# A change to a kernel

A Trainium2 kernel in raw Bass. Each change is traced through the code before it is run; then its result is given, and at the end why.

## The inputs

The reference program's inputs, by name, type and shape:

~~~text
x: float32 [128, 64, 128]
ctx_1024: float32 [128, 64, 128]
L0_xattn_Wq: float32 [128, 128]
L0_xattn_bq: float32 [128]
L0_xattn_Wk: float32 [128, 128]
L0_xattn_bk: float32 [128]
L0_xattn_Wv: float32 [128, 128]
L0_xattn_bv: float32 [128]
L0_xattn_Wo: float32 [128, 128]
L0_xattn_bo: float32 [128]
L0_ffn_weight: float32 [128, 128]
L0_ffn_bias: float32 [128]
L0_ffn_so_conv_w: float32 [32, 4]
L0_ffn_so_conv_b: float32 [32]
L0_ffn_so_gamma: float32 [32]
L0_ffn_so_beta: float32 [32]
L0_ffn_so_lin_w: float32 [128, 32]
L0_ffn_so_lin_b: float32 [128]
L0_ffn_si_conv_w: float32 [32, 4]
L0_ffn_si_conv_b: float32 [32]
L0_ffn_si_gamma: float32 [32]
L0_ffn_si_beta: float32 [32]
L0_ffn_si_lin_w: float32 [128, 32]
L0_ffn_si_lin_b: float32 [128]
~~~

## The kernel

This version passes the check below. Parts that the changes do not touch are left out, as marked.

~~~python
from contextlib import ExitStack
import numpy as np
import concourse.bass as bass
from concourse import mybir
F32 = mybir.dt.float32
BF16 = mybir.dt.bfloat16
ALU = mybir.AluOpType
ACT = mybir.ActivationFunctionType
AX = mybir.AxisListType
BATCH, SEQ, DIM, HEADS = 128, 64, 128, 16
DH = DIM // HEADS
PAIRS = 4
GROUPS = BATCH // (2 * PAIRS)
TILES = GROUPS * PAIRS
GTOK = PAIRS * 2 * SEQ
HALF = PAIRS * SEQ
PARTS = 3
RUNS = (3, 2, 1)
ROWS = sum(RUNS) * DH
STRIDE = 4
MROWS = 2 * ROWS
KROWS = MROWS + 4
VW = DH + 1
GATES = DIM // 4
TOPK = 32
LN_EPS = 1e-5
BN_EPS = 1e-5
# ... lines 28 to 30 left out
STACKS = 3
CTX_RING = 4
# ... lines 33 to 38 left out
def wait(eng, sem, value):
    if value > 0:
        eng.wait_ge(sem, value)
def build(nc, x, ctxT, wq, wk, wv, wo, bqk, bv, bo, bf, ffn_w, conv, gate_cols, lin_w, ident, minus_rows, ones_row, out):
    with ExitStack() as ctx:
        def sb(name, shape, dt=F32):
            return ctx.enter_context(nc.sbuf_tensor(name, shape, dt))
        def ps(name, shape, dt=F32):
            return ctx.enter_context(nc.psum_tensor(name, shape, dt))
        def sem(name):
            return ctx.enter_context(nc.semaphore(name))
        xr = sb("xr", [128, TILES, DIM])
        x2n = [sb(f"x2n{s}", [128, PAIRS, DIM]) for s in range(2)]
        gates = sb("gates", [2 * GATES + 1, TILES * 128])
        qst = [sb(f"qst{s}", [128, HEADS, HALF], BF16) for s in range(STACKS)]
        kst = [sb(f"kst{s}", [128, HEADS, PAIRS, 2, SEQ], BF16) for s in range(STACKS)]
        cT = [sb(f"cT{s}", [128, PAIRS, 2 * SEQ]) for s in range(CTX_RING)]
        xn = [sb(f"xn{s}", [128, PAIRS, DIM]) for s in range(2)]
        xnT = sb("xnT", [128, 2, PAIRS, SEQ])
        q32 = sb("q32", [128, GTOK])
        k32 = sb("k32", [128, GTOK])
        q_rest = sb("q_rest", [128, GTOK])
        k_rest = sb("k_rest", [128, GTOK])
        q_parts = sb("q_parts", [128, PARTS, GTOK], BF16)
        k_parts = sb("k_parts", [128, PARTS, GTOK], BF16)
        vx = [sb(f"vx{s}", [128, PAIRS, HEADS, 2 * VW]) for s in range(2)]
        pT = sb("pT", [128, PT_RING, HEADS // 2, SEQ])
        attn = sb("attn", [128, 2, 2, DIM])
        attnT = sb("attnT", [128, 2, 2, 2 * SEQ])
        den = sb("den", [128, 2, HEADS, 2])
        x2T = sb("x2T", [128, GTOK])
        m32 = sb("m32", [128, 2, 2, HEADS])
        m_parts = sb("m_parts", [128, 2, 2, 2, HEADS], BF16)
        mT = sb("mT", [64, 2, 128], BF16)
        st1 = sb("st1", [128, PAIRS, 6])
# ... lines 74 to 81 stand in the diff
        nm2 = sb("nm2", [128, TILES])
        gate_st = sb("gate_st", [2 * GATES, GROUPS, 6])
        gate_ag = sb("gate_ag", [2 * GATES, 2])
        gate_ab = sb("gate_ab", [2 * GATES, 4])
        idf = sb("idf", [128, 128])
        idb = sb("idb", [128, 128], BF16)
        wq_sb = sb("wq_sb", [128, DIM])
        wk_sb = sb("wk_sb", [128, DIM])
        wv_sb = sb("wv_sb", [128, DIM])
        wo_sb = sb("wo_sb", [128, DIM])
        wf_sb = sb("wf_sb", [128, DIM])
        conv_sb = sb("conv_sb", [128, 2 * GATES])
        lin_sb = sb("lin_sb", [2 * GATES + 1, 2 * DIM])
        bqk_sb = sb("bqk_sb", [128, 2])
        bv_wide = sb("bv_wide", [128, 128])
        bo_row = sb("bo_row", [128, DIM])
        bf_row = sb("bf_row", [128, DIM])
        gcol = sb("gcol", [2 * GATES, 3])
        half_neg = sb("half_neg", [128, PAIRS])
        nothing = sb("nothing", [128, 2])
        picked, expd, gated_x, full_s, y_sb = [], [], [], [], []
        for s in range(2):
            room = kst[s][:, :, :, :, :].bitcast(F32).rearrange("r h p a m -> r (h p a m)")
            picked.append(room[:, 0:1024].rearrange("p (t c) -> p t c", t=PAIRS))
            expd.append(room[:, 1024:2048].rearrange("p (t c) -> p t c", t=PAIRS))
# ... lines 107 to 109 left out
        q_scratch = [nc.dram_tensor(f"q_scratch{s}", (2, PARTS, 128, HALF), BF16).ap() for s in range(2)]
        k_scratch = [nc.dram_tensor(f"k_scratch{s}", (2, PARTS, 128, HALF), BF16).ap() for s in range(2)]
        xsT = q32
# ... lines 113 to 115 left out
        neg_max = [sb(f"neg_max{s}", [128, 2 * PAIRS]) for s in range(2)]
        sums = [sb(f"sums{s}", [128, 2 * PAIRS]) for s in range(2)]
        rsum = [sb(f"rsum{s}", [128, 2 * PAIRS]) for s in range(2)]
        ps_turn = ps("ps_turn", [128, GTOK])
        ps_proj = ps("ps_proj", [128, GTOK])
        ps_row = [ps(f"ps_row{i}", [128, 4, 2, SEQ]) for i in range(2)]
        ps_col = [ps(f"ps_col{i}", [128, HEADS // 2, SEQ]) for i in range(2)]
        ps_pv = ps("ps_pv", [128, 512])
        ps_mix = ps("ps_mix", [128, 512])
        ps_logits = [[b[:, :, :, :].rearrange("q h a t -> q (h a t)").rearrange("q (t c) -> q t c", t=2) for b in ps_row],
                     [b[:, :, :].rearrange("q h t -> q (h t)").rearrange("q (t c) -> q t c", t=2) for b in ps_col]]
        pv_flat = ps_pv[:, 0:HEADS * 2 * VW]
        pv_view = pv_flat.rearrange("q (h a v) -> q h a v", a=2, v=VW)
        id_in, qk_in, rest_in, rows_in = sem("id_in"), sem("qk_in"), sem("rest_in"), sem("rows_in")
        x_in = [sem(f"x_in{s}") for s in range(4)]
        ctx_in = [sem(f"ctx_in{s}") for s in range(CTX_RING)]
        q_moved = [sem(f"q_moved{s}") for s in range(STACKS)]
        k_moved = [sem(f"k_moved{s}") for s in range(STACKS)]
        q_out = [sem(f"q_out{s}") for s in range(2)]
        k_out = [sem(f"k_out{s}") for s in range(2)]
        m_moved = [[sem(f"m_moved{h}{s}") for s in range(STACKS)] for h in range(2)]
        pe_xT, pe_q, pe_k, pe_v = sem("pe_xT"), sem("pe_q"), sem("pe_k"), sem("pe_v")
        pe_row, pe_col, pe_pv = sem("pe_row"), sem("pe_col"), sem("pe_pv")
        pe_mT, pe_attnT, pe_out = sem("pe_mT"), sem("pe_attnT"), sem("pe_out")
        pe_x2T, pe_conv, pe_bias = sem("pe_x2T"), sem("pe_conv"), sem("pe_bias")
        act_ln1, act_xT, act_q, act_k, act_v = (sem(f"act_{n}") for n in ("ln1", "xT", "q", "k", "v"))
        act_mT, act_exp, act_attnT = sem("act_mT"), sem("act_exp"), sem("act_attnT")
        act_ln2, act_x2T, act_conv, act_gelu = (sem(f"act_{n}") for n in ("ln2", "x2T", "conv", "gelu"))
        dve_st1, dve_ag1, dve_st2, dve_ag2 = (sem(f"dve_{n}") for n in ("st1", "ag1", "st2", "ag2"))
# ... lines 145 to 157 stand in the diff
        def there(g):
            return 0 <= g < GROUPS
        def tile(tensor, g):
            return tensor[:, PAIRS * g:PAIRS * (g + 1), :]
        def upto(n):
            return min(n, GROUPS)
        def slot(g):
            return g % STACKS
        def uses(g):
            return g // STACKS + 1
        block = ctx.enter_context(nc.Block())
        @block.sync
        def _(sp):
            def load_x(g):
                if g >= 4:
                    wait(sp, dve_ag1, g - 3)
                sp.dma_start(tile(xr, g), tile(x, g)).then_inc(x_in[g % 4], 16)
            def load_ctx(g):
                wait(sp, pe_v, g - CTX_RING + 1)
# ... lines 177 to 202 stand in the diff
                    sp.dma_start(scratch[s][a].rearrange("n c t -> c n t"),
                                 parts[:, :, a * HALF:(a + 1) * HALF]).then_inc(done[s], 16)
# ... lines 205 to 210 stand in the diff
                        src = scratch[s][a, first:first + n].rearrange("n (i h) t -> (n i) (h t)", h=HEADS)
                        rows = spread(a, n)
                        dst = (kst[d][rows, :, :, a, :].rearrange("r h p m -> r (h p) m") if to_keys
                               else qst[d][rows, :, :].rearrange("r h t -> r (h t)"))
                        if to_keys:
                            src = src.rearrange("r (x m) -> r x m", m=SEQ)
                        sp.dma_start(dst, src).then_inc(moved[d], 16)
            for t in range(FIRST, LAST + 1):
                if there(t + 1):
                    wait(sp, act_mT, 2 * t)
# ... lines 221 to 235 stand in the diff
        @block.tensor
        def _(pe):
            def k_cols(s, rows, h, p):
                return kst[s][0:rows, h, p, :, :].rearrange("r a m -> r (a m)")
            def key_side(g, hp, j):
                s = slot(g)
                if j == 0:
                    wait(pe, m_moved[hp][s], 16 * uses(g))
                if g < STACKS and hp == 0 and j == 0:
                    pe.wait_ge(rows_in, 16 * STACKS)
                for pp in range(2):
                    p = 2 * hp + pp
                    wait(pe, act_exp, 8 * g + 4 * hp + 2 * j + pp - 1)
                    for hh in range(HEADS // 2):
                        h = j * (HEADS // 2) + hh
                        mm = pe.matmul(ps_col[pp][:, hh, :], k_cols(s, KROWS, h, p),
                                       qst[s][0:KROWS, h, p * SEQ:(p + 1) * SEQ], start=True, stop=True)
                    mm.then_inc(pe_col, 1)
            def values(g, hp, j):
# ... lines 255 to 260 left out
                for hh in range(HEADS // 2):
                    h = j * (HEADS // 2) + hh
                    for pp in range(2):
                        mm = pe.matmul(pv_flat[pp * SEQ:(pp + 1) * SEQ, h * 2 * VW:(h + 1) * 2 * VW],
                                       pT[:, 2 * j + pp, hh, :], vx[s][:, 2 * hp + pp, h, :], start=True, stop=True)
                mm.then_inc(pe_pv, 1)
            def turn_attn(g, hp):
# ... lines 268 to 272 left out
                for a in range(2):
                    mm = pe.transpose(ps_mix[:, a * 128:(a + 1) * 128], attn[:, hp, a, :], idf[:, :])
# ... lines 275 to 400 left out
            def logits(g):
                s = g % 2
                wait(pe, act_gelu, g + 1)
                if g == 0:
                    pe.wait_ge(dve_max, 8 * GROUPS)
                    pe.wait_ge(act_exp, 8 * GROUPS)
                for p in range(PAIRS):
                    if p % 2 == 0:
                        wait(pe, a2_exp, 2 * (g - 2) + p // 2 + 1)
                        wait(pe, d2_rep, 8 * (g - 2) + p // 2 + 1)
                    cols = slice((PAIRS * g + p) * 128, (PAIRS * g + p + 1) * 128)
                    mm = pe.matmul(ps_logits[s][p // 2][:, p % 2, :], gates[:, cols], lin_sb[:, :], start=True, stop=True)
                    if p % 2 == 1:
                        mm.then_inc(p2_lin, 1)
            for t in range(-1, GROUPS + 1):
                if there(t + 1):
                    logits(t + 1)
                if there(t):
                    wait(pe, a2_x2T, t)
                    wait(pe, a2_x2, t + 1)
                    for p in range(PAIRS):
                        mm = pe.transpose(ps_turn[:, p * 128:(p + 1) * 128], x2n[t % 2][:, p, :], idf[:, :])
                    mm.then_inc(p2_x2T, 1)
                    wait(pe, a2_x2T, t + 1)
                    wait(pe, a2_full, t)
                    for p in range(PAIRS):
                        mm = pe.matmul(ps_proj[:, p * DIM:(p + 1) * DIM], x2T[:, p * 128:(p + 1) * 128], wf_sb[:, :],
                                       start=True, stop=True)
# ... lines 429 to 447 stand in the diff
                wait(act, pe_col, 8 * g + b + 1)
                wait(act, pe_pv, 4 * g + (b - PT_RING) // 2 + 1)
                act.activation(pT[:, b % PT_RING, :, :], ps_col[b % 2][:, :, :], ACT.Exp, scale=SCALE).then_inc(act_exp, 1)
            def norm(g, dst, rs, nm, first):
                for p in range(PAIRS):
                    n = first + p
                    ins = act.activation(dst[:, p, :], xr[:, PAIRS * g + p, :], ACT.Identity, bias=nm[:, n:n + 1], scale=rs[:, n:n + 1])
# ... lines 455 to 461 stand in the diff
            def queries_out(g):
                wait(act, pe_q, g + 1)
                wait(act, dve_split, 4 * g)
                act.activation(q32[:, :], ps_proj[:, :], ACT.Identity, bias=bqk_sb[:, 0:1]).then_inc(act_q, 1)
            def values_out(g):
# ... lines 467 to 469 left out
                if g == 0:
                    act.wait_ge(dve_frame, 4)
                for half in range(2):
                    rows = slice(half * SEQ, (half + 1) * SEQ)
                    ins = act.activation(vx[s][rows, :, :, half * VW:half * VW + DH],
                                         ps_proj[rows, :].rearrange("k (p h i) -> k p h i", p=PAIRS, i=DH), ACT.Copy)
                ins.then_inc(act_v, 1)
            def max_out(g, hp):
                wait(act, pe_mT, 2 * g + hp + 1)
                if g >= 1:
                    wait(act, m_moved[hp][slot(g - 1)], 16 * uses(g - 1))
                act.activation(mT[:, hp, :], ps_mix[0:64, 0:64].bitcast(BF16), ACT.Copy).then_inc(act_mT, 1)
                wait(act, pe_col, 8 * (g - STACKS + 1))
                wait(act, act_mT, 2 * g + hp + 1)
                act.dma_start(qst[slot(g)][MROWS:KROWS, :, hp * 128:(hp + 1) * 128],
                              mT[:, hp, :]).then_inc(m_moved[hp][slot(g)], 16)
            def attn_out(g, hp):
# ... lines 487 to 492 stand in the diff
                c, d, e, n, q = there(t), there(t - 1), there(t - 2), there(t + 3), there(t + 2)
                if d:
                    exp_half(t - 1, 0)
                    exp_half(t - 1, 1)
                    max_out(t - 1, 1)
                if q and t > FIRST + 1:
                    keys_out(t + 2)
                if d:
                    exp_half(t - 1, 2)
                    exp_half(t - 1, 3)
# ... lines 503 to 509 stand in the diff
                    attn_out(t - 1, 0)
                    exp_half(t - 1, 4)
                    exp_half(t - 1, 5)
                if c:
                    max_out(t, 0)
                if e:
                    wait(act, pe_x2T, t - 1)
                    wait(act, pe_conv, t - 2)
                    act.activation(x2T[:, :], ps_turn[:, :], ACT.Copy).then_inc(act_x2T, 1)
                if c:
                    values_out(t)
                if d:
# ... lines 522 to 528 stand in the diff
                    if t == 2:
                        act.wait_ge(rest_in, 16 * RESTS)
                    wait(act, pe_conv, t - 1)
                    g0 = (t - 2) * GTOK
                    act.activation(gates[0:2 * GATES, g0:g0 + GTOK], ps_proj[0:2 * GATES, :], ACT.Identity,
                                   bias=gcol[:, 0:1]).then_inc(act_conv, 1)
                if n:
                    wait(act, pe_xT, t + 4)
                    wait(act, pe_q, t + 3)
                    act.activation(xnT[:, :, :, :], ps_turn[:, :].rearrange("c (p a s) -> c a p s", a=2, s=SEQ),
                                   ACT.Copy).then_inc(act_xT, 1)
                if d:
                    attn_out(t - 1, 1)
            def again(g):
                wait(act, pe_x2T, GROUPS)
# ... lines 544 to 569 stand in the diff
                    wait(act, p2_full, t)
                    act.activation(x2T[:, :], ps_turn[:, :], ACT.Copy).then_inc(a2_x2T, 1)
                    wait(act, g2_sum, 4 * (t - 2) + 1)
                    wait(act, d2_rsum, t - 1)
                    for p in range(PAIRS):
                        if p % 2 == 0:
                            wait(act, g2_neg, 2 * t + p // 2 + 1)
                            wait(act, d2_rep, 8 * t + p // 2 + 1)
                        for gate in range(2):
                            n = 2 * p + gate
                            ins = act.activation(expd[s][:, p, gate * DIM:(gate + 1) * DIM],
                                                 ps_logits[s][p // 2][:, p % 2, gate * DIM:(gate + 1) * DIM], ACT.Exp,
# ... lines 582 to 588 stand in the diff
                    act.activation(xsT[:, :], ps_pv[:, :], ACT.Copy).then_inc(a2_xsT, 1)
                    wait(act, p2_yin, t)
                    wait(act, g2_sum, 4 * (t - 1))
                    for p in range(PAIRS):
# ... lines 593 to 598 stand in the diff
                    s = t % 2
                    wait(act, p2_full, t + 1)
                    wait(act, d2_rsum, t + 1)
                    for p in range(PAIRS):
                        ins = act.activation(full_s[s][:, p, :], ps_proj[:, p * DIM:(p + 1) * DIM], ACT.Copy,
                                             scale=rsum[s][:, 2 * p:2 * p + 1])
                    ins.then_inc(a2_full, 1)
        @block.vector
        def _(dve):
            def stats(g, st, ag, st_sem, ag_sem, used, used_count):
                wait(dve, ag_sem, g)
                for p in range(PAIRS):
                    ins = dve.bn_stats(st[:, p, :], xr[:, PAIRS * g + p, :])
                ins.then_inc(st_sem, 1)
                wait(dve, used, used_count)
                wait(dve, st_sem, g + 1)
                for p in range(PAIRS):
                    ins = dve.bn_aggr(ag[:, p, :], st[:, p, :])
                ins.then_inc(ag_sem, 1)
# ... lines 618 to 624 left out
            def max_parts(g, hp):
# ... lines 626 to 629 left out
                dve.tensor_tensor(m_parts[:, hp, :, 1, :], m32[:, hp, :, :], m_parts[:, hp, :, 0, :],
                                  ALU.subtract).then_inc(dve_m, 1)
            def normalise(g, hp):
                wait(dve, pe_pv, 4 * g + 2 * hp + 2)
                wait(dve, dve_attn, 2 * (g - 1) + hp + 1)
                dve.reciprocal(den[:, hp, :, :], pv_view[:, :, :, DH]).then_inc(dve_den, 1)
                wait(dve, pe_attnT, 2 * (g - 1) + hp + 1)
                wait(dve, dve_den, 2 * g + hp + 1)
                for a in range(2):
                    ins = dve.tensor_tensor(attn[:, hp, a, :].rearrange("q (h i) -> q h i", i=DH), pv_view[:, :, a, 0:DH],
                                            den[:, hp, :, a].unsqueeze(2).broadcast_to([128, HEADS, DH]), ALU.mult)
                ins.then_inc(dve_attn, 1)
            def residual(g, hp):
                wait(dve, pe_out, 2 * g + hp + 1)
                wait(dve, gp_xb, g + 1)
                part = xr[:, PAIRS * g + 2 * hp:PAIRS * g + 2 * hp + 2, :]
                dve.tensor_tensor(part, part, ps_mix[:, 0:2 * DIM].rearrange("q (p c) -> q p c", p=2), ALU.add).then_inc(dve_x1, 1)
            def split_queries(g):
                wait(dve, act_q, g + 1)
                if g >= 1:
                    wait(dve, q_out[(g - 1) % 2], WRITES * ((g - 1) // 2 + 1))
                wait(dve, dve_split, 4 * g)
                dve.tensor_copy(q_parts[:, 0, :], q32[:, :]).then_inc(dve_split, 1)
                wait(dve, dve_split, 4 * g + 1)
                dve.tensor_tensor(q_rest[:, :], q32[:, :], q_parts[:, 0, :], ALU.subtract).then_inc(dve_split, 1)
                wait(dve, dve_split, 4 * g + 2)
# ... lines 656 to 664 stand in the diff
                    wait(dve, act_conv, g + 1)
                    dve.bn_stats(gate_st[:, g, :], gates[0:2 * GATES, g * GTOK:(g + 1) * GTOK]).then_inc(dve_gate, 1)
                if t == 0:
                    dve.tensor_copy(idb[:, :], idf[:, :]).then_inc(dve_idb, 1)
                    dve.wait_ge(pe_bias, 1)
                    dve.wait_ge(rest_in, 16 * RESTS)
                    dve.tensor_tensor(bo_row[:, :], bo_row[:, :], ps_mix[:, 0:DIM], ALU.add).then_inc(dve_bias, 1)
                if there(t):
                    row_max(t, 0)
# ... lines 674 to 694 stand in the diff
                    normalise(t - 1, 0)
                if there(t):
                    row_max(t, 3)
                    max_parts(t, 0)
                    row_max(t, 4)
                if there(t - 1):
# ... lines 701 to 706 stand in the diff
                    normalise(t - 1, 1)
                if there(t):
                    row_max(t, 6)
                    row_max(t, 7)
# ... lines 711 to 716 stand in the diff
                s = g % 2
# ... lines 718 to 729 stand in the diff
                        ins.then_inc(d2_max, 1)
                    for half in range(2):
# ... lines 732 to 738 stand in the diff
                        ins.then_inc(d2_rep, 1)
                    if rnd == (3 if g == 0 else 2):
# ... lines 741 to 759 stand in the diff
                wait(pool, act_ln1, g + 1)
                pool.tensor_tensor(tile(xr, g), tile(xr, g), bo_row[:, :].unsqueeze(1).broadcast_to([128, PAIRS, DIM]),
                                   ALU.add).then_inc(gp_xb, 1)
            def split_keys(g):
# ... lines 764 to 801 stand in the diff
                    wait(pool, a2_left, t - 1)
                    for half in range(2):
# ... lines 804 to 810 stand in the diff
                                       ALU.subtract).then_inc(g2_gate, 1)
                    wait(pool, g2_gate, g + 1)
                    wait(pool, a2_x2, g + 1)
                    pool.tensor_tensor(gated_x[s][:, :, :], expd[s][:, :, DIM:2 * DIM], x2n[s][:, :, :],
                                       ALU.mult).then_inc(g2_xs, 1)
                    wait(pool, a2_full, g + 1)
                    wait(pool, out_done[s], 16 * (g // 2))
                    pool.tensor_tensor(y_sb[s][:, :, :], expd[s][:, :, 0:DIM], full_s[s][:, :, :], ALU.mult).then_inc(g2_sum, 1)
                    wait(pool, g2_sum, 4 * g + 1)
                    pool.tensor_tensor(y_sb[s][:, :, :], y_sb[s][:, :, :], tile(xr, g), ALU.add).then_inc(g2_sum, 1)
                    wait(pool, g2_sum, 4 * g + 2)
                    pool.tensor_tensor(y_sb[s][:, :, :], y_sb[s][:, :, :],
                                       bf_row[:, :].unsqueeze(1).broadcast_to([128, PAIRS, DIM]), ALU.add).then_inc(g2_sum, 1)
                    wait(pool, g2_sum, 4 * g + 3)
                    wait(pool, a2_yin, g + 1)
                    pool.tensor_tensor(y_sb[s][:, :, :], y_sb[s][:, :, :], yin[:, :, :], ALU.add).then_inc(g2_sum, 1)
_INPUTS = ("x", "ctxT", "wq", "wk", "wv", "wo", "bqk", "bv", "bo", "bf", "ffn_w", "conv", "gate_cols", "lin_w",
           "ident", "minus_rows", "ones_row")
def layouts(inp):
    f = np.float32
    p = {n.replace("L0_", ""): np.asarray(v) for n, v in inp.items()}
    def by_group(a):
        return a.reshape(GROUPS, 2, PAIRS, SEQ, DIM)
    order = np.arange(DIM).reshape(HEADS, DH).T.reshape(-1)
# ... lines 835 to 870 left out
~~~

## The check

Each version is built for the chip and then run in the instruction-level simulator with its race detector on. The run must end, and the outputs must be finite and agree with the reference within bounds. A version can fail by a data race, a semaphore race, a deadlock, NaN or inf, wrong values, a read of memory that it has not written, or a refusal by the build. The simulator fills memory that was never written with NaN and refuses most reads of bytes that still belong to an earlier tile.

## Change 1, to the kernel above

~~~diff
--- before.py
+++ after.py
@@ -74,8 +74,6 @@
         st2 = sb("st2", [128, PAIRS, 6])
         ag1 = sb("ag1", [128, PAIRS, 2])
         ag2 = sb("ag2", [128, PAIRS, 2])
-        ve1 = sb("ve1", [128, PAIRS])
-        ve2 = sb("ve2", [128, PAIRS])
         rs1 = sb("rs1", [128, PAIRS])
         rs2 = sb("rs2", [128, TILES])
         nm1 = sb("nm1", [128, PAIRS])
@@ -145,13 +143,15 @@
         dve_max, dve_mhi, dve_m = sem("dve_max"), sem("dve_mhi"), sem("dve_m")
         dve_den, dve_attn, dve_x1, dve_gate = (sem(f"dve_{n}") for n in ("den", "attn", "x1", "gate"))
         dve_split, dve_bias = sem("dve_split"), sem("dve_bias")
-        dve_half, dve_idb, dve_zero, dve_frame = sem("dve_half"), sem("dve_idb"), sem("dve_zero"), sem("dve_frame")
+        dve_half, dve_idb, dve_frame = sem("dve_half"), sem("dve_idb"), sem("dve_frame")
+        dve_ksplit, dve_ab = sem("dve_ksplit"), sem("dve_ab")
         gp_rs1, gp_rs2, gp_split, gp_xb, gp_bn = (sem(f"gp_{n}") for n in ("rs1", "rs2", "split", "xb", "bn"))
         gp_zero = sem("gp_zero")
         p2_x2T, p2_lin, p2_full, p2_xsT, p2_yin = (sem(f"p2_{n}") for n in ("x2T", "lin", "full", "xsT", "yin"))
         a2_x2T, a2_exp, a2_left, a2_full, a2_xsT, a2_yin = (sem(f"a2_{n}") for n in ("x2T", "exp", "left", "full", "xsT", "yin"))
         a2_x2 = sem("a2_x2")
         d2_max, d2_rep, d2_rsum = sem("d2_max"), sem("d2_rep"), sem("d2_rsum")
+        d2_last, d2_out = sem("d2_last"), sem("d2_out")
         g2_neg, g2_gate, g2_xs, g2_sum = (sem(f"g2_{n}") for n in ("neg", "gate", "xs", "sum"))
         out_done = [sem(f"out_done{s}") for s in range(2)]
         FIRST, LAST = -3, GROUPS + 1
@@ -177,26 +177,21 @@
                 sp.dma_start(cT[g % CTX_RING][:, :, :], ctxT[:, g]).then_inc(ctx_in[g % CTX_RING], 16)
             load_x(0)
             load_ctx(0)
-            for dst, src in ((wk_sb, wk), (bqk_sb, bqk), (wq_sb, wq)):
-                sp.dma_start(dst[:, :], src).then_inc(qk_in, 16)
             sp.dma_start(idf[:, :], ident).then_inc(id_in, 16)
-            load_x(1)
-            load_ctx(1)
+            for g in (1, 2):
+                load_x(g)
+                load_ctx(g)
             for dst, src in ((wv_sb, wv), (wo_sb, wo), (bv_wide, bv), (bo_row, bo), (conv_sb, conv), (gcol, gate_cols),
                              (wf_sb, ffn_w), (lin_sb, lin_w), (bf_row, bf)):
                 sp.dma_start(dst[:, :], src).then_inc(rest_in, 16)
             sp.dma_start(gates[2 * GATES:2 * GATES + 1, :], ones_row).then_inc(rest_in, 16)
-            for s in range(STACKS):
-                if s == 1:
-                    sp.wait_ge(gp_zero, 1)
+            def write_parts(g, parts, scratch, done, moved):
+                s = g % 2
+                if parts is k_parts:
+                    wait(sp, dve_ksplit, 4)
+                    wait(sp, gp_split, 4 * g)
                 else:
-                    sp.wait_ge(dve_zero, s // 2 + 1)
-                if s == 2:
-                    load_x(2)
-                sp.dma_start(kst[s][MROWS:KROWS, :, :, :, :].rearrange("r h p a m -> r (h p a m)"), minus_rows).then_inc(rows_in, 16)
-            def write_parts(g, parts, scratch, done, moved, ready):
-                s = g % 2
-                wait(sp, ready, 4 * g + 4)
+                    wait(sp, dve_split, 4 * g + 4)
                 if g >= 2:
                     wait(sp, moved[slot(g - 2)], STACK * uses(g - 2))
                 for a in range(2):
@@ -205,6 +200,8 @@
             def stack(g, scratch, done, moved, to_keys):
                 s, d = g % 2, slot(g)
                 wait(sp, done[s], WRITES * (g // 2 + 1))
+                if g < STACKS:
+                    wait(sp, gp_zero, g + 1)
                 for a in range(2):
                     for n in RUNS:
                         first = PARTS - n if to_keys else 0
@@ -221,15 +218,23 @@
                     wait(sp, pe_col, 8 * (t - 1))
                     stack(t + 1, k_scratch, k_out, k_moved, True)
                     stack(t + 1, q_scratch, q_out, q_moved, False)
+                if t == -1:
+                    for s in range(STACKS):
+                        wait(sp, gp_zero, s + 1)
+                        sp.dma_start(kst[s][MROWS:KROWS, :, :, :, :].rearrange("r h p a m -> r (h p a m)"),
+                                     minus_rows).then_inc(rows_in, 16)
                 if 3 <= t + 5 < GROUPS:
                     load_x(t + 5)
-                if 2 <= t + 3 < GROUPS:
+                if 3 <= t + 3 < GROUPS:
                     load_ctx(t + 3)
                 if there(t + 2):
-                    write_parts(t + 2, k_parts, k_scratch, k_out, k_moved, gp_split)
-                    write_parts(t + 2, q_parts, q_scratch, q_out, q_moved, dve_split)
+                    write_parts(t + 2, k_parts, k_scratch, k_out, k_moved)
+                    write_parts(t + 2, q_parts, q_scratch, q_out, q_moved)
             for g in range(GROUPS):
-                wait(sp, g2_sum, 4 * g + 4)
+                if g < GROUPS - 1:
+                    wait(sp, g2_sum, 4 * g + 4)
+                else:
+                    sp.wait_ge(d2_out, 4)
                 sp.dma_start(tile(out, g), y_sb[g % 2][:, :, :]).then_inc(out_done[g % 2], 16)
             for s in range(2):
                 sp.wait_ge(out_done[s], 16 * GROUPS // 2)
@@ -429,19 +434,35 @@
                     mm.then_inc(p2_full, 1)
                 if there(t - 1):
                     s = (t - 1) % 2
-                    wait(pe, g2_xs, t)
-                    wait(pe, a2_xsT, t - 1)
                     if t == 1:
                         pe.wait_ge(dve_attn, 2 * GROUPS)
-                    for p in range(PAIRS):
-                        mm = pe.transpose(ps_pv[:, p * 128:(p + 1) * 128], gated_x[s][:, p, :], idf[:, :])
-                    mm.then_inc(p2_xsT, 1)
-                    wait(pe, a2_xsT, t)
-                    wait(pe, a2_yin, t - 1)
-                    for p in range(PAIRS):
-                        mm = pe.matmul(ps_mix[:, p * DIM:(p + 1) * DIM], xsT[:, p * 128:(p + 1) * 128], wf_sb[:, :],
-                                       start=True, stop=True)
-                    mm.then_inc(p2_yin, 1)
+                    wait(pe, a2_xsT, t - 1)
+                    if t < GROUPS:
+                        wait(pe, g2_xs, t)
+                        for p in range(PAIRS):
+                            mm = pe.transpose(ps_pv[:, p * 128:(p + 1) * 128], gated_x[s][:, p, :], idf[:, :])
+                        mm.then_inc(p2_xsT, 1)
+                        wait(pe, a2_xsT, t)
+                        wait(pe, a2_yin, t - 1)
+                        for p in range(PAIRS):
+                            mm = pe.matmul(ps_mix[:, p * DIM:(p + 1) * DIM], xsT[:, p * 128:(p + 1) * 128], wf_sb[:, :],
+                                           start=True, stop=True)
+                        mm.then_inc(p2_yin, 1)
+                    else:
+                        pe.wait_ge(d2_last, 2)
+                        pe.wait_ge(a2_x2T, GROUPS)
+                        pe.wait_ge(a2_full, GROUPS)
+                        pe.wait_ge(a2_yin, GROUPS - 1)
+                        for half, bank in enumerate((ps_pv, ps_turn)):
+                            for p in range(2 * half, 2 * half + 2):
+                                mm = pe.transpose(bank[:, p * 128:(p + 1) * 128], gated_x[s][:, p, :], idf[:, :])
+                            mm.then_inc(p2_xsT, 1)
+                        for half, bank in enumerate((ps_mix, ps_proj)):
+                            pe.wait_ge(a2_xsT, GROUPS + half)
+                            for p in range(2 * half, 2 * half + 2):
+                                mm = pe.matmul(bank[:, p * DIM:(p + 1) * DIM], xsT[:, p * 128:(p + 1) * 128], wf_sb[:, :],
+                                               start=True, stop=True)
+                            mm.then_inc(p2_yin, 1)
         @block.scalar
         def _(act):
             def exp_half(g, b):
@@ -455,7 +476,8 @@
                 return ins
             def keys_out(g):
                 wait(act, pe_k, g + 1)
-                wait(act, gp_split, 4 * g)
+                wait(act, dve_ksplit, 4 * min(g, 1))
+                wait(act, gp_split, 4 * (g - 1))
                 act.activation(k32[:, :].rearrange("c (a p m) -> c p a m", a=2, p=PAIRS),
                                ps_proj[:, :].rearrange("c (p a m) -> c p a m", a=2, p=PAIRS), ACT.Identity,
                                bias=bqk_sb[:, 1:2]).then_inc(act_k, 1)
@@ -487,6 +509,10 @@
                 wait(act, pe_attnT, 2 * g + hp + 1)
                 act.activation(attnT[:, hp, :, :].rearrange("d p (a s) -> d a p s", a=2),
                                ps_mix[:, 0:256].rearrange("d (a p s) -> d a p s", a=2, p=2), ACT.Copy).then_inc(act_attnT, 1)
+            for dst, src in ((wk_sb, wk), (bqk_sb, bqk), (wq_sb, wq)):
+                act.dma_start(dst[:, :], src).then_inc(qk_in, 16)
+            act.wait_ge(dve_half, 2)
+            act.activation(nothing[:, 1:2], nothing[:, 0:1], ACT.Identity)
             act.wait_ge(qk_in, 48)
             keys_out(0)
             for t in range(FIRST, LAST + 1):
@@ -503,7 +529,7 @@
                 if q:
                     queries_out(t + 2)
                 if e:
-                    wait(act, gp_rs2, 4 * (t - 2) + 4)
+                    wait(act, gp_rs2, 2 * (t - 2) + 2)
                     wait(act, pe_x2T, t - 3)
                     norm(t - 2, x2n[t % 2], rs2, nm2, PAIRS * (t - 2)).then_inc(act_ln2, 1)
                 if d:
@@ -522,7 +548,7 @@
                     exp_half(t - 1, 6)
                     exp_half(t - 1, 7)
                 if n:
-                    wait(act, gp_rs1, 4 * (t + 3) + 4)
+                    wait(act, gp_rs1, 2 * (t + 3) + 2)
                     wait(act, pe_xT, t + 2)
                     norm(t + 3, xn[(t + 3) % 2], rs1, nm1, 0).then_inc(act_ln1, 1)
                 if e:
@@ -544,26 +570,35 @@
                 wait(act, p2_x2T, g - 1)
                 wait(act, g2_xs, g - 1)
                 norm(g, x2n[g % 2], rs2, nm2, PAIRS * g).then_inc(a2_x2, 1)
-            again(0)
-            again(1)
-            act.wait_ge(dve_half, 2)
             act.activation(nothing[:, 1:2], nothing[:, 0:1], ACT.Gelu)
             act.wait_ge(act_conv, GROUPS)
-            act.wait_ge(gp_bn, 5)
+            act.wait_ge(dve_ab, 3)
             for g in range(GROUPS):
                 part = gates[0:2 * GATES, g * GTOK:(g + 1) * GTOK]
                 act.activation(part, part, ACT.Gelu, bias=gate_ab[:, 3:4], scale=gate_ab[:, 2:3]).then_inc(act_gelu, 1)
+                if g == 0:
+                    again(0)
+                    again(1)
             for t in range(-1, GROUPS + 1):
                 if there(t - 1):
                     s = (t - 1) % 2
-                    for p in range(PAIRS):
-                        if p % 2 == 0:
-                            wait(act, d2_rep, 8 * (t - 1) + 7 + p // 2)
-                        for gate in range(2):
-                            part = picked[s][:, p, gate * DIM:(gate + 1) * DIM]
-                            n = 2 * p + gate
-                            ins = act.activation(part, part, ACT.Exp, bias=neg_max[s][:, n:n + 1])
-                    ins.then_inc(a2_left, 1)
+                    def left(p, gate):
+                        part = picked[s][:, p, gate * DIM:(gate + 1) * DIM]
+                        n = 2 * p + gate
+                        return act.activation(part, part, ACT.Exp, bias=neg_max[s][:, n:n + 1])
+                    if t < GROUPS:
+                        for p in range(PAIRS):
+                            if p % 2 == 0:
+                                wait(act, d2_rep, 8 * (t - 1) + 7 + p // 2)
+                            for gate in range(2):
+                                ins = left(p, gate)
+                        ins.then_inc(a2_left, 1)
+                    else:
+                        for gate in (1, 0):
+                            wait(act, d2_rep, 8 * GROUPS - gate)
+                            for p in range(PAIRS):
+                                ins = left(p, gate)
+                            ins.then_inc(a2_left, 1)
                 if there(t):
                     s = t % 2
                     wait(act, p2_x2T, t + 1)
@@ -582,7 +617,7 @@
                                                  bias=neg_max[s][:, n:n + 1], accum_out=sums[s][:, n:n + 1])
                         if p % 2 == 1:
                             ins.then_inc(a2_exp, 1)
-                if there(t - 1):
+                if there(t - 1) and t < GROUPS:
                     s = (t - 1) % 2
                     wait(act, p2_xsT, t)
                     wait(act, p2_yin, t - 1)
@@ -593,6 +628,12 @@
                         ins = act.activation(yin[:, p, :], ps_mix[:, p * DIM:(p + 1) * DIM], ACT.Copy,
                                              scale=rsum[s][:, 2 * p + 1:2 * p + 2])
                     ins.then_inc(a2_yin, 1)
+                if t == GROUPS:
+                    wait(act, p2_yin, GROUPS - 1)
+                    for half, bank in enumerate((ps_pv, ps_turn)):
+                        cols = slice(half * 256, half * 256 + 256)
+                        wait(act, p2_xsT, GROUPS + half)
+                        act.activation(xsT[:, cols], bank[:, cols], ACT.Copy).then_inc(a2_xsT, 1)
                 if t >= 1 and there(t + 1):
                     again(t + 1)
                 if there(t):
@@ -656,9 +697,17 @@
                 dve.tensor_copy(q_parts[:, 1, :], q_rest[:, :]).then_inc(dve_split, 1)
                 wait(dve, dve_split, 4 * g + 3)
                 dve.tensor_tensor(q_parts[:, 2, :], q_rest[:, :], q_parts[:, 1, :], ALU.subtract).then_inc(dve_split, 1)
+            def split_first_keys():
+                dve.wait_ge(act_k, 1)
+                dve.tensor_copy(k_parts[:, 2, :], k32[:, :]).then_inc(dve_ksplit, 1)
+                dve.wait_ge(dve_ksplit, 1)
+                dve.tensor_tensor(k_rest[:, :], k32[:, :], k_parts[:, 2, :], ALU.subtract).then_inc(dve_ksplit, 1)
+                dve.wait_ge(dve_ksplit, 2)
+                dve.tensor_copy(k_parts[:, 1, :], k_rest[:, :]).then_inc(dve_ksplit, 1)
+                dve.wait_ge(dve_ksplit, 3)
+                dve.tensor_tensor(k_parts[:, 0, :], k_rest[:, :], k_parts[:, 1, :], ALU.subtract).then_inc(dve_ksplit, 1)
             dve.memset(half_neg[:, :], -0.5).then_inc(dve_half, 1)
             dve.memset(nothing[:, :], 0.0).then_inc(dve_half, 1)
-            dve.memset(kst[0][:, :, :, :, :].bitcast(F32).rearrange("r h p a m -> r (h p a m)"), 0.0).then_inc(dve_zero, 1)
             for t in range(FIRST, LAST + 2):
                 if there(t - 3):
                     g = t - 3
@@ -674,21 +723,14 @@
                 if there(t - 2):
                     residual(t - 2, 1)
                     wait(dve, dve_x1, 2 * (t - 2) + 2)
-                    stats(t - 2, st2, ag2, dve_st2, dve_ag2, gp_rs2, 4 * (t - 2))
+                    stats(t - 2, st2, ag2, dve_st2, dve_ag2, gp_rs2, 2 * (t - 2))
                 if there(t):
                     row_max(t, 1)
                 if there(t + 3):
                     wait(dve, x_in[(t + 3) % 4], 16 * ((t + 3) // 4 + 1))
-                    stats(t + 3, st1, ag1, dve_st1, dve_ag1, gp_rs1, 4 * (t + 3))
+                    stats(t + 3, st1, ag1, dve_st1, dve_ag1, gp_rs1, 2 * (t + 3))
                 if t == FIRST + 1:
-                    dve.memset(kst[2][:, :, :, :, :].bitcast(F32).rearrange("r h p a m -> r (h p a m)"), 0.0).then_inc(dve_zero, 1)
-                    for s in range(2):
-                        dve.memset(vx[s][:, :, :, :].rearrange("k p h v -> k (p h v)"), 0.0).then_inc(dve_frame, 1)
-                    dve.wait_ge(dve_frame, 2)
-                    for s in range(2):
-                        for a in range(2):
-                            ins = dve.memset(vx[s][a * SEQ:(a + 1) * SEQ, :, :, a * VW + DH], 1.0)
-                        ins.then_inc(dve_frame, 1)
+                    split_first_keys()
                 if there(t):
                     row_max(t, 2)
                 if there(t - 1):
@@ -701,6 +743,14 @@
                     residual(t - 1, 0)
                 if there(t + 2):
                     split_queries(t + 2)
+                if t == FIRST + 1:
+                    for s in range(2):
+                        dve.memset(vx[s][:, :, :, :].rearrange("k p h v -> k (p h v)"), 0.0).then_inc(dve_frame, 1)
+                    dve.wait_ge(dve_frame, 2)
+                    for s in range(2):
+                        for a in range(2):
+                            ins = dve.memset(vx[s][a * SEQ:(a + 1) * SEQ, :, :, a * VW + DH], 1.0)
+                        ins.then_inc(dve_frame, 1)
                 if there(t):
                     row_max(t, 5)
                 if there(t - 1):
@@ -711,6 +761,12 @@
                     max_parts(t, 1)
             dve.wait_ge(dve_gate, GROUPS)
             dve.bn_aggr(gate_ag[:, :], gate_st[:, :, :].rearrange("c g n -> c (g n)")).then_inc(dve_gate, 1)
+            dve.wait_ge(gp_bn, 1)
+            dve.tensor_tensor(gate_ab[:, 2:3], gate_ab[:, 0:1], gcol[:, 1:2], ALU.mult).then_inc(dve_ab, 1)
+            dve.wait_ge(dve_ab, 1)
+            dve.tensor_tensor(gate_ab[:, 1:2], gate_ab[:, 2:3], gate_ag[:, 0:1], ALU.mult).then_inc(dve_ab, 1)
+            dve.wait_ge(dve_ab, 2)
+            dve.tensor_tensor(gate_ab[:, 3:4], gcol[:, 2:3], gate_ab[:, 1:2], ALU.subtract).then_inc(dve_ab, 1)
             def chain(n):
                 return n // 2, slice((n % 2) * DIM, (n % 2 + 1) * DIM)
             for g in range(GROUPS):
@@ -718,12 +774,14 @@
                 wait(dve, g2_neg, 2 * (g - 1))
                 for rnd in range(TOPK // 8):
                     top = top_first[s] if rnd == 0 else top_next
+                    by_gate = g == GROUPS - 1 and rnd == 3
+                    sets = (range(1, 8, 2), range(0, 8, 2)) if by_gate else (range(0, 4), range(4, 8))
                     for half in range(2):
                         if rnd == 0:
                             wait(dve, p2_lin, 2 * g + half + 1)
                         else:
-                            wait(dve, d2_rep, 8 * g + 2 * rnd - 1 + half)
-                        for n in range(4 * half, 4 * half + 4):
+                            wait(dve, d2_rep, 8 * g + 2 * rnd - 1 + (1 if by_gate else half))
+                        for n in sets[half]:
                             p, cols = chain(n)
                             src = ps_logits[s][half][:, p % 2, cols] if rnd == 0 else picked[s][:, p, cols]
                             ins = dve.max(top[:, n, :], src)
@@ -732,7 +790,7 @@
                         wait(dve, d2_max, 8 * g + 2 * rnd + 1 + half)
                         if rnd == 0:
                             wait(dve, g2_gate, g - 1)
-                        for n in range(4 * half, 4 * half + 4):
+                        for n in sets[half]:
                             p, cols = chain(n)
                             src = ps_logits[s][half][:, p % 2, cols] if rnd == 0 else picked[s][:, p, cols]
                             ins = dve.match_replace(picked[s][:, p, cols], top[:, n, :], src, PICKED)
@@ -741,19 +799,36 @@
                         wait(dve, a2_exp, 2 * g + 2)
                         wait(dve, a2_yin, g - 1)
                         dve.reciprocal(rsum[s][:, :], sums[s][:, :]).then_inc(d2_rsum, 1)
+            s = (GROUPS - 1) % 2
+            inner, outer = slice(DIM, 2 * DIM), slice(0, DIM)
+            dve.wait_ge(a2_left, GROUPS)
+            dve.tensor_tensor(expd[s][:, :, inner], expd[s][:, :, inner], picked[s][:, :, inner], ALU.subtract).then_inc(d2_last, 1)
+            dve.wait_ge(d2_last, 1)
+            dve.wait_ge(a2_x2, GROUPS)
+            dve.tensor_tensor(gated_x[s][:, :, :], expd[s][:, :, inner], x2n[s][:, :, :], ALU.mult).then_inc(d2_last, 1)
+            dve.wait_ge(a2_left, GROUPS + 1)
+            dve.tensor_tensor(expd[s][:, :, outer], expd[s][:, :, outer], picked[s][:, :, outer], ALU.subtract).then_inc(d2_last, 1)
+            dve.wait_ge(d2_last, 3)
+            dve.wait_ge(a2_full, GROUPS)
+            dve.tensor_tensor(expd[s][:, :, outer], expd[s][:, :, outer], full_s[s][:, :, :], ALU.mult).then_inc(d2_last, 1)
+            dve.wait_ge(d2_last, 4)
+            dve.wait_ge(g2_sum, 4 * (GROUPS - 1) + 1)
+            dve.tensor_tensor(y_sb[s][:, :, :], y_sb[s][:, :, :], expd[s][:, :, outer], ALU.add).then_inc(d2_last, 1)
+            dve.wait_ge(d2_last, 5)
+            for half, bank in enumerate((ps_mix, ps_proj)):
+                dve.wait_ge(p2_yin, GROUPS + half)
+                for p in range(2 * half, 2 * half + 2):
+                    dve.scalar_tensor_tensor(y_sb[s][:, p, :], bank[:, p * DIM:(p + 1) * DIM], rsum[s][:, 2 * p + 1:2 * p + 2],
+                                             y_sb[s][:, p, :], ALU.mult, ALU.add).then_inc(d2_out, 1)
         @block.gpsimd
         def _(pool):
-            def rstd(g, ag, ve, rs, nm, ready, out_sem, used):
-                wait(pool, out_sem, 4 * g)
+            def rstd(g, ag, rs, nm, ready, out_sem, used):
+                wait(pool, out_sem, 2 * g)
                 wait(pool, ready, g + 1)
-                pool.tensor_scalar(ve[:, :], ag[:, :, 1], LN_EPS, None, ALU.add).then_inc(out_sem, 1)
                 wait(pool, used, g)
-                wait(pool, out_sem, 4 * g + 1)
-                pool.tensor_tensor(rs, ve[:, :], half_neg[:, :], ALU.pow).then_inc(out_sem, 1)
-                wait(pool, out_sem, 4 * g + 2)
-                pool.tensor_tensor(nm, ag[:, :, 0], rs, ALU.mult).then_inc(out_sem, 1)
-                wait(pool, out_sem, 4 * g + 3)
-                pool.tensor_scalar(nm, nm, -1.0, None, ALU.mult).then_inc(out_sem, 1)
+                pool.scalar_tensor_tensor(rs, ag[:, :, 1], LN_EPS, half_neg[:, :], ALU.add, ALU.pow).then_inc(out_sem, 1)
+                wait(pool, out_sem, 2 * g + 1)
+                pool.scalar_tensor_tensor(nm, ag[:, :, 0], -1.0, rs, ALU.mult, ALU.mult).then_inc(out_sem, 1)
             def add_bias(g):
                 if g == 0:
                     pool.wait_ge(dve_bias, 1)
@@ -764,38 +839,32 @@
                 wait(pool, act_k, g + 1)
                 if g >= 1:
                     wait(pool, k_out[(g - 1) % 2], WRITES * ((g - 1) // 2 + 1))
-                wait(pool, gp_split, 4 * g)
+                wait(pool, gp_split, 4 * (g - 1))
                 pool.tensor_copy(k_parts[:, 2, :], k32[:, :]).then_inc(gp_split, 1)
-                wait(pool, gp_split, 4 * g + 1)
+                wait(pool, gp_split, 4 * (g - 1) + 1)
                 pool.tensor_tensor(k_rest[:, :], k32[:, :], k_parts[:, 2, :], ALU.subtract).then_inc(gp_split, 1)
-                wait(pool, gp_split, 4 * g + 2)
+                wait(pool, gp_split, 4 * (g - 1) + 2)
                 pool.tensor_copy(k_parts[:, 1, :], k_rest[:, :]).then_inc(gp_split, 1)
-                wait(pool, gp_split, 4 * g + 3)
+                wait(pool, gp_split, 4 * (g - 1) + 3)
                 pool.tensor_tensor(k_parts[:, 0, :], k_rest[:, :], k_parts[:, 1, :], ALU.subtract).then_inc(gp_split, 1)
-            pool.memset(kst[1][:, :, :, :, :].bitcast(F32).rearrange("r h p a m -> r (h p a m)"), 0.0).then_inc(gp_zero, 1)
+            def zero(slot):
+                pool.memset(kst[slot][:, :, :, :, :].bitcast(F32).rearrange("r h p a m -> r (h p a m)"), 0.0).then_inc(gp_zero, 1)
+            zero(0)
             pool.wait_ge(dve_half, 1)
             for t in range(FIRST, LAST + 1):
                 if there(t - 2):
                     part = slice(PAIRS * (t - 2), PAIRS * (t - 1))
-                    rstd(t - 2, ag2, ve2, rs2[:, part], nm2[:, part], dve_ag2, gp_rs2, act_ln2)
+                    rstd(t - 2, ag2, rs2[:, part], nm2[:, part], dve_ag2, gp_rs2, act_ln2)
                 if t > FIRST + 1 and there(t + 2):
                     split_keys(t + 2)
                 if there(t + 3):
-                    rstd(t + 3, ag1, ve1, rs1[:, :], nm1[:, :], dve_ag1, gp_rs1, act_ln1)
-                if t == FIRST:
-                    split_keys(0)
+                    rstd(t + 3, ag1, rs1[:, :], nm1[:, :], dve_ag1, gp_rs1, act_ln1)
+                if t <= FIRST + 1:
+                    zero(t - FIRST + 1)
                 if there(t + 1):
                     add_bias(t + 1)
             pool.wait_ge(dve_gate, GROUPS + 1)
-            pool.tensor_scalar(gate_ab[:, 0:1], gate_ag[:, 1:2], BN_EPS, None, ALU.add).then_inc(gp_bn, 1)
-            pool.wait_ge(gp_bn, 1)
-            pool.tensor_tensor(gate_ab[:, 1:2], gate_ab[:, 0:1], half_neg[0:2 * GATES, 0:1], ALU.pow).then_inc(gp_bn, 1)
-            pool.wait_ge(gp_bn, 2)
-            pool.tensor_tensor(gate_ab[:, 2:3], gate_ab[:, 1:2], gcol[:, 1:2], ALU.mult).then_inc(gp_bn, 1)
-            pool.wait_ge(gp_bn, 3)
-            pool.tensor_tensor(gate_ab[:, 0:1], gate_ab[:, 2:3], gate_ag[:, 0:1], ALU.mult).then_inc(gp_bn, 1)
-            pool.wait_ge(gp_bn, 4)
-            pool.tensor_tensor(gate_ab[:, 3:4], gcol[:, 2:3], gate_ab[:, 0:1], ALU.subtract).then_inc(gp_bn, 1)
+            pool.scalar_tensor_tensor(gate_ab[:, 0:1], gate_ag[:, 1:2], BN_EPS, half_neg[0:2 * GATES, 0:1], ALU.add, ALU.pow).then_inc(gp_bn, 1)
             for t in range(0, GROUPS + 1):
                 if there(t):
                     s = t % 2
@@ -804,7 +873,12 @@
                         wait(pool, d2_max, 8 * t + 1 + half)
                         part = slice(4 * half, 4 * half + 4)
                         pool.tensor_scalar(neg_max[s][:, part], top_first[s][:, part, 0], -1.0, None, ALU.mult).then_inc(g2_neg, 1)
-                if there(t - 1):
+                if t == GROUPS:
+                    g, s = t - 1, (t - 1) % 2
+                    wait(pool, out_done[s], 16 * (g // 2))
+                    pool.tensor_tensor(y_sb[s][:, :, :], tile(xr, g), bf_row[:, :].unsqueeze(1).broadcast_to([128, PAIRS, DIM]),
+                                       ALU.add).then_inc(g2_sum, 1)
+                elif there(t - 1):
                     g, s = t - 1, (t - 1) % 2
                     wait(pool, a2_left, g + 1)
                     pool.tensor_tensor(expd[s][:, :, :], expd[s][:, :, :], picked[s][:, :, :],
~~~

### Trace

1. Hunks in order.
 - `ve1`, `ve2` go; `dve_zero` goes; `dve_ksplit`, `dve_ab`, `d2_last`, `d2_out` come.
 - SP: weight loads leave its queue; groups 1 and 2 load early; `minus_rows` moves to t == -1; `write_parts` picks its wait; `stack` waits `gp_zero`; the last store waits `d2_out`.
 - PE: the last trip uses `ps_pv`/`ps_turn`, then `ps_mix`/`ps_proj`.
 - ACT: weight DMAs, a dummy Identity, new `gp_rs*` counts, `again(0/1)` moved, last trip split by gate.
 - DVE: `split_first_keys`, frame memsets later, `gate_ab` arithmetic, last round by gate, a closing chain.
 - Pool: two-instruction `rstd`, three zero fills, one-instruction `gp_bn`, short last trip.

2. `rstd`. It increments `out_sem` twice per group. For g=0, `rs` gives 1, and `nm` waits for 1 and gives 2. `norm` waits `2 * (t + 3) + 2` at t=-3, which is 2. For g=1, `wait(pool, out_sem, 2)` and `used` >= 1 precede the overwrite of `rs1`. `bn_aggr` of g waits `2 * g`, so both readers of `ag` in g-1 have finished. The value is (var + eps)^-0.5, then (mean * -1) * rs, as before. Is the fused operation legal on Pool? All operands are SBUF fp32 with matching [128, 4] shapes, and Pool already ran `ALU.pow`. The Trainium skill does not list this instruction for Pool, so a small doubt stays open.

3. Does every `kst` slot get zeroed before use? `zero(0)` comes first; t=-3 calls `zero(1)` and t=-2 calls `zero(2)`, for counts 1, 2, 3. `stack(0)` waits for 1, `stack(1)` for 2, `stack(2)` for 3. `minus_rows` waits `s + 1` for each slot. Rows 96:100 are not those of the stack (MROWS = 96). PE waits `rows_in` for 48 in the first three groups. These bytes are covered.

4. Can SP stall at t=-1 on `gp_zero` 3? `zero(2)` follows `rstd(1)`, which needs `dve_ag1` 2 and `act_ln1` 1. DVE runs `stats(1)` at t=-2 before `split_first_keys()`, needing `gp_rs1` 2 from `rstd(0)`. ACT reaches `norm(0)` after `keys_out(0)`, whose weights are on ACT's own queue ahead of the wait. `add_bias(0)` with its `dve_bias` wait is at pool t=-1, after `zero(2)`. No edge returns to SP: x, ctx and the rest loads are already issued.

5. Loads. Groups 0, 1, 2 load first. The loop gives `load_x(3)` at t=-2 and `load_ctx(3)` at t=0. None is missing or doubled. `load_ctx(2)` waits on `pe_v` for -1, meaning nothing. `qk_in` still totals 48.

6. Key split. DVE handles group 0 with `dve_ksplit` 1 to 4, each step waiting for the last. Pool handles g >= 1, since t > -2 starts with `split_keys(1)`, with base `4 * (g - 1)` = 0 and end 4. `write_parts(0)` waits `dve_ksplit` 4, `write_parts(1)` waits `gp_split` 4. `keys_out(1)` waits `dve_ksplit` 4 before overwriting `k32`; `keys_out(2)` waits `gp_split` 4. Does Pool race DVE on `k_rest`? `act_k` >= 2 comes after `dve_ksplit` 4, and `k_out[0]` covers the DMA read of `k_parts`. Ordered.

7. DVE at t=-2 runs stats(1), first keys, `split_queries(0)`, then frames. `queries_out(0)` sits at ACT t=-2 and depends on no frame. `values_out(0)` at t=0 waits `dve_frame` 4. The late frames hold up nothing in a cycle.

8. The dummy Identity reads `nothing` after `dve_half` 2. The later Gelu rewrites column 1; ACT is strict FIFO, and ACT has meanwhile waited on its own later `act_mT` completions.

9. Batch norm. Pool writes column 0 with `gp_bn` 1 after `dve_gate` 17. DVE makes column 2 = gamma * column 0, column 1 = column 2 * mean, column 3 = beta - column 1, with `dve_ab` 1, 2, 3. ACT waits for 3. `gcol` is covered by DVE's `rest_in` wait at t=0. `again(0)` and `again(1)` after the first Gelu need only `pe_x2T`; `logits(0)` needs only `act_gelu`. No cycle.

10. Last round, g=15, rnd=3. `by_gate` makes both halves wait `d2_rep` 120+6-1+1 = 126, so both halves of round 2 are complete before the odd/even regrouping reads `picked` and rewrites `top_next`. Odd chains give 127, even chains 128. ACT waits `128 - gate`: 127 for gate 1, 128 for gate 0. `a2_left` goes 15, 16, 17, and DVE waits for 16 and 17. The chain number n % 2 is the gate, so the columns match.

11. `gated_x[1]` is now written by DVE. Has PE finished group 13's transposes? ACT at t=14 waits `p2_xsT` 14 and only later raises `a2_left` to 16, which DVE waits for. `a2_x2` 16 comes from `again(15)` at t=14. `expd[1]` comes under `a2_exp` 32, waited in round 2 before the reciprocal. Lines giving `gated_x`, `full_s`, `y_sb` their places are left out; no overlap is assumed.

12. PE at t=16. `d2_last` 2 means `gated_x` is ready. `a2_xsT` 15 frees `ps_pv`; `a2_x2T` 16 frees `ps_turn`; `a2_full` 16 frees `ps_proj`; `a2_yin` 15 frees `ps_mix`. Do ACT or DVE meet PE in one bank? ACT reads `ps_pv` after `p2_xsT` 16 while PE fills `ps_turn`; DVE reads `ps_mix` after `p2_yin` 16 while PE fills `ps_proj`. The banks are distinct. `xsT` is free after ACT's `p2_yin` 15; ACT's second half writes columns 256:512 while PE reads 0:256.

13. Could the tail lock? DVE waits `a2_left` 16, needing `d2_rep` 127, already issued. ACT's gate 0 needs 128, also ahead of the DVE tail. Then PE goes on `d2_last` 2, ACT on `p2_xsT`, PE on `a2_xsT`, DVE on `p2_yin`. It moves one way.

14. Output. Pool's trip t=16 waits `out_done[1]` 112 = seven stores, writes xr + bf and makes `g2_sum` 60+1 = 61, the value DVE awaits. DVE adds outer * full (after `a2_full` 16), waits `d2_last` 5, then adds bank * `rsum` for four pairs. Only one input is PSUM, as VectorE requires. `rsum[1]` was written by DVE; ACT's `d2_rsum` 16 wait before `a2_full` 16 orders it. `d2_out` reaches 4 and SP waits for 4; `g2_sum` 64 is awaited by nobody. Final `out_done` is 128 each.

15. Weighing. Every changed count closes. The riskiest new access is the DVE write of `gated_x[1]` against PE's old reads, closed by `dve.wait_ge(a2_left, GROUPS)` through ACT's `p2_xsT` wait. What remains is Pool's acceptance of the fused instruction and the hidden placements. The forecast is a pass.

Verdict before the run: it passes the check (chance of passing: 85 in 100).

### Result

The version was refused by the build.

~~~text
ValueError: I-10062: Engine Pool is invalid for TensorScalarPtr instruction. Must be DVE. A scalar_tensor_tensor runs only on the Vector engine (DVE), and the compiler refuses the program. Use nc.vector.scalar_tensor_tensor
  line 942, in kernel: build(nc, *args)
  line 823, in build: @block.gpsimd
  line 861, in _: rstd(t + 3, ag1, rs1[:, :], nm1[:, :], dve_ag1, gp_rs1, act_ln1)
  line 829, in rstd: pool.scalar_tensor_tensor(rs, ag[:, :, 1], LN_EPS, half_neg[:, :], ALU.add, ALU.pow).then_inc(out_sem, 1)
~~~

## Trying a fix

The message refuses `scalar_tensor_tensor` on Pool: only DVE may run it. Its innermost line, 829, is the `rs` instruction, reached from the `rstd(t + 3, ...)` call at line 861. Step 2 left this legality open. Change 1 fused the Pool arithmetic there, and the same slip stands in the `nm` instruction and in the `gate_ab` line before DVE's `gp_bn` wait. A repair needs Pool instructions the passing version used, with a wait between dependent ones. Staying on Pool leaves the engine order alone; computing in place in `rs` and `gate_ab[:, 0:1]` keeps `ve1` and `ve2` gone. `rstd` then gives four increments per group, so both `norm` waits and both `stats` counts must follow, and `gp_bn` must reach 2.

~~~diff
--- before.py
+++ after.py
@@ -530,5 +530,5 @@
                     queries_out(t + 2)
                 if e:
-                    wait(act, gp_rs2, 2 * (t - 2) + 2)
+                    wait(act, gp_rs2, 4 * (t - 2) + 4)
                     wait(act, pe_x2T, t - 3)
                     norm(t - 2, x2n[t % 2], rs2, nm2, PAIRS * (t - 2)).then_inc(act_ln2, 1)
@@ -549,5 +549,5 @@
                     exp_half(t - 1, 7)
                 if n:
-                    wait(act, gp_rs1, 2 * (t + 3) + 2)
+                    wait(act, gp_rs1, 4 * (t + 3) + 4)
                     wait(act, pe_xT, t + 2)
                     norm(t + 3, xn[(t + 3) % 2], rs1, nm1, 0).then_inc(act_ln1, 1)
@@ -724,10 +724,10 @@
                     residual(t - 2, 1)
                     wait(dve, dve_x1, 2 * (t - 2) + 2)
-                    stats(t - 2, st2, ag2, dve_st2, dve_ag2, gp_rs2, 2 * (t - 2))
+                    stats(t - 2, st2, ag2, dve_st2, dve_ag2, gp_rs2, 4 * (t - 2))
                 if there(t):
                     row_max(t, 1)
                 if there(t + 3):
                     wait(dve, x_in[(t + 3) % 4], 16 * ((t + 3) // 4 + 1))
-                    stats(t + 3, st1, ag1, dve_st1, dve_ag1, gp_rs1, 2 * (t + 3))
+                    stats(t + 3, st1, ag1, dve_st1, dve_ag1, gp_rs1, 4 * (t + 3))
                 if t == FIRST + 1:
                     split_first_keys()
@@ -762,5 +762,5 @@
             dve.wait_ge(dve_gate, GROUPS)
             dve.bn_aggr(gate_ag[:, :], gate_st[:, :, :].rearrange("c g n -> c (g n)")).then_inc(dve_gate, 1)
-            dve.wait_ge(gp_bn, 1)
+            dve.wait_ge(gp_bn, 2)
             dve.tensor_tensor(gate_ab[:, 2:3], gate_ab[:, 0:1], gcol[:, 1:2], ALU.mult).then_inc(dve_ab, 1)
             dve.wait_ge(dve_ab, 1)
@@ -824,10 +824,14 @@
         def _(pool):
             def rstd(g, ag, rs, nm, ready, out_sem, used):
-                wait(pool, out_sem, 2 * g)
+                wait(pool, out_sem, 4 * g)
                 wait(pool, ready, g + 1)
                 wait(pool, used, g)
-                pool.scalar_tensor_tensor(rs, ag[:, :, 1], LN_EPS, half_neg[:, :], ALU.add, ALU.pow).then_inc(out_sem, 1)
-                wait(pool, out_sem, 2 * g + 1)
-                pool.scalar_tensor_tensor(nm, ag[:, :, 0], -1.0, rs, ALU.mult, ALU.mult).then_inc(out_sem, 1)
+                pool.tensor_scalar(rs, ag[:, :, 1], LN_EPS, None, ALU.add).then_inc(out_sem, 1)
+                wait(pool, out_sem, 4 * g + 1)
+                pool.tensor_tensor(rs, rs, half_neg[:, :], ALU.pow).then_inc(out_sem, 1)
+                wait(pool, out_sem, 4 * g + 2)
+                pool.tensor_tensor(nm, ag[:, :, 0], rs, ALU.mult).then_inc(out_sem, 1)
+                wait(pool, out_sem, 4 * g + 3)
+                pool.tensor_scalar(nm, nm, -1.0, None, ALU.mult).then_inc(out_sem, 1)
             def add_bias(g):
                 if g == 0:
@@ -865,5 +869,7 @@
                     add_bias(t + 1)
             pool.wait_ge(dve_gate, GROUPS + 1)
-            pool.scalar_tensor_tensor(gate_ab[:, 0:1], gate_ag[:, 1:2], BN_EPS, half_neg[0:2 * GATES, 0:1], ALU.add, ALU.pow).then_inc(gp_bn, 1)
+            pool.tensor_scalar(gate_ab[:, 0:1], gate_ag[:, 1:2], BN_EPS, None, ALU.add).then_inc(gp_bn, 1)
+            pool.wait_ge(gp_bn, 1)
+            pool.tensor_tensor(gate_ab[:, 0:1], gate_ab[:, 0:1], half_neg[0:2 * GATES, 0:1], ALU.pow).then_inc(gp_bn, 1)
             for t in range(0, GROUPS + 1):
                 if there(t):
~~~

All three fused Pool instructions go, and the replacements use operations that Pool ran in the passing version. The first write of `rs` stays behind the `used` wait, and every count of `gp_rs1`, `gp_rs2` and `gp_bn` matches the longer chains. In-place elementwise writes already occur on `nm`. The remaining risk is a fault of the change that the refusal hid, most likely in the closing DVE chain or the left-out placements; a pass is more likely. Chance of passing: 80 in 100.

The patched version passed the check.

The run confirms that the refusal is gone and that no further fault shows in the check; the patched version was not run on a chip. The patch cures the fault by using instructions that Pool may run. It gives up the two-instruction `rstd` and the one-instruction `gp_bn` step, while `ve1` and `ve2` stay gone. Pool instructions are not the only repair for the `nm` instruction, as the text before the patch has it: the message itself names the same form on DVE. The `gate_ab` hunk was not tested apart from the `rstd` hunks. No other printed place needs mending.

## Why change 1 failed

The rule that decides comes from the message: this instruction form belongs to the Vector engine, whatever its operands and ALU operations. Before the change, Pool's printed arithmetic reached the same values through `tensor_scalar` and `tensor_tensor`, which the build accepts there. Values, semaphores and timing play no part in the refusal.

On a chip. The build refuses this version, so no program exists and nothing reaches a chip.

The trace in hindsight. Step 2 was at the faulty line and weighed it wrongly. It asked whether the fused operation is legal on Pool, then leaned on "All operands are SBUF fp32 with matching [128, 4] shapes, and Pool already ran `ALU.pow`". That supports the operands and the ALU operation, not the instruction form on that engine: the printed Pool code used `pow` only through `tensor_tensor`. In the shown lines before the change Pool has no `scalar_tensor_tensor`, so the diff brought an instruction to an engine with no precedent for it.

The doubt was left open and then priced low in step 15, whose "Every changed count closes" concerns semaphores only. Step 9 passed over the same form, written into `gate_ab[:, 0:1]`, without asking about legality. Step 14 checked the PSUM operand of the form on DVE, which is the legal engine.

Step 9 also said that `logits(0)` needs only `act_gelu`; the printed code makes it wait for `dve_max` and `act_exp` at `8 * GROUPS` as well, which come from the first pass and close no cycle. The counts recomputed in steps 10 and 14 hold: 126, 127, 128, 112 and 61. The patched version, which keeps the rest of the change, passed, and no second fault showed.

To carry over. When a change puts an instruction form on an engine, by fusing two instructions or otherwise, check that the form itself is allowed on that engine, apart from its operands and ALU operations; `scalar_tensor_tensor` is accepted only on DVE.
